# Four-part loading and folding of the up/gate weights, and a new assignment of the first attention unit's PSUM copies between ScalarE and VectorE

A Trainium2 kernel in raw Bass, reviewed for correctness before it was run.

## The reference

~~~python
import numpy as np
import jax
import jax.numpy as jnp
def _softmax(x, axis=-1):
    return jax.nn.softmax(x, axis=axis)
def _gelu(x):
    return jax.nn.gelu(x, approximate=True)
def _silu(x):
    return jax.nn.silu(x)
def _sigmoid(x):
    return jax.nn.sigmoid(x)
def _layernorm(x, axis=-1, eps=1e-05):
    m = jnp.mean(x, axis=axis, keepdims=True)
    v = jnp.var(x, axis=axis, keepdims=True)
    return (x - m) / jnp.sqrt(v + eps)
def _scatter_add(tgt, idx, src, axis=0):
    return tgt.at[idx].add(src)
def _segment_sum(src, seg, n):
    return jax.ops.segment_sum(src, seg, n)
kernel_name = 'mk_recurrent_d1_jaxref_r8_0072ec'
def setup_inputs(seed: int=0):
    np.random.seed(seed)
    _w = jnp.asarray
    def _L0_attn_setup():
        import jax, jax.numpy as jnp
        import numpy as np
        B, T, D, H = (2, 256, 256, 16)
        DH = D // H
        ROPE_BASE = 10000.0
        def _rope(x, cos, sin):
            x0 = x[..., 0::2]
            x1 = x[..., 1::2]
            r0 = cos * x0 - sin * x1
            r1 = sin * x0 + cos * x1
            return jnp.stack((r0, r1), axis=-1).reshape(x.shape)
        key = jax.random.key(seed)
        ks = jax.random.split(key, 5)
        s = D ** (-0.5)
        return {'X': jax.random.normal(ks[0], (B, T, D), dtype=jnp.float32), 'Wq': jax.random.normal(ks[1], (D, D), dtype=jnp.float32) * s, 'Wk': jax.random.normal(ks[2], (D, D), dtype=jnp.float32) * s, 'Wv': jax.random.normal(ks[3], (D, D), dtype=jnp.float32) * s, 'Wo': jax.random.normal(ks[4], (D, D), dtype=jnp.float32) * s}
    _L0_attn_in = _L0_attn_setup()
    def _L0_ffn_setup():
        import jax, jax.numpy as jnp
        import numpy as np
        HIDDEN = 256
        INTER = 1024
        SCALE = 64.0
        def fwht(x):
            orig_shape = x.shape
            n = orig_shape[-1]
            x = x.reshape(-1, n)
            h = 1
            while h < n:
                x = x.reshape(-1, n // (2 * h), 2, h)
                a, b = (x[:, :, 0, :], x[:, :, 1, :])
                x = jnp.stack([a + b, a - b], axis=2).reshape(-1, n)
                h *= 2
            return (x / jnp.sqrt(jnp.asarray(n, x.dtype))).reshape(orig_shape)
        key = jax.random.key(seed)
        ks = jax.random.split(key, 8)
        inp = jax.random.normal(ks[0], (4, 256, HIDDEN), dtype=jnp.float32)
        SU_ug = jnp.where(jax.random.bernoulli(ks[1], 0.5, (HIDDEN,)), 1.0, -1.0).astype(jnp.float32)
        SU_dp = jnp.where(jax.random.bernoulli(ks[2], 0.5, (INTER,)), 1.0, -1.0).astype(jnp.float32)
        Wscale_ug = jax.random.uniform(ks[3], (2 * INTER,), jnp.float32, 0.5, 1.5)
        Wscale_dp = jax.random.uniform(ks[4], (HIDDEN,), jnp.float32, 0.5, 1.5)
        W_up = jax.random.normal(ks[5], (INTER, HIDDEN), dtype=jnp.float32) * 0.02
        W_gate = jax.random.normal(ks[6], (INTER, HIDDEN), dtype=jnp.float32) * 0.02
        W_down = jax.random.normal(ks[7], (HIDDEN, INTER), dtype=jnp.float32) * 0.02
        return {'input': inp, 'SU_ug': SU_ug, 'SU_dp': SU_dp, 'Wscale_ug': Wscale_ug, 'Wscale_dp': Wscale_dp, 'W_up': W_up, 'W_gate': W_gate, 'W_down': W_down}
    _L0_ffn_in = _L0_ffn_setup()
    _d = {'L0_attn_X': _L0_attn_in['X'], 'L0_attn_Wq': _L0_attn_in['Wq'], 'L0_attn_Wk': _L0_attn_in['Wk'], 'L0_attn_Wv': _L0_attn_in['Wv'], 'L0_attn_Wo': _L0_attn_in['Wo'], 'L0_ffn_SU_ug': _L0_ffn_in['SU_ug'], 'L0_ffn_SU_dp': _L0_ffn_in['SU_dp'], 'L0_ffn_Wscale_ug': _L0_ffn_in['Wscale_ug'], 'L0_ffn_Wscale_dp': _L0_ffn_in['Wscale_dp'], 'L0_ffn_W_up': _L0_ffn_in['W_up'], 'L0_ffn_W_gate': _L0_ffn_in['W_gate'], 'L0_ffn_W_down': _L0_ffn_in['W_down']}
    _x0 = _d['L0_attn_X']
    _d['L0_attn_X'] = jax.random.normal(jax.random.fold_in(jax.random.key(seed), 1), (4, 1024, 256), dtype=_x0.dtype)
    del _x0
    return _d
def reference(L0_attn_X, L0_attn_Wq, L0_attn_Wk, L0_attn_Wv, L0_attn_Wo, L0_ffn_SU_ug, L0_ffn_SU_dp, L0_ffn_Wscale_ug, L0_ffn_Wscale_dp, L0_ffn_W_up, L0_ffn_W_gate, L0_ffn_W_down):
    def _L0_attn_ref(X, Wq, Wk, Wv, Wo):
        import jax, jax.numpy as jnp
        import numpy as np
        B, T, D, H = (2, 256, 256, 16)
        DH = D // H
        ROPE_BASE = 10000.0
        def _rope(x, cos, sin):
            x0 = x[..., 0::2]
            x1 = x[..., 1::2]
            r0 = cos * x0 - sin * x1
            r1 = sin * x0 + cos * x1
            return jnp.stack((r0, r1), axis=-1).reshape(x.shape)
        b, t, d = X.shape
        Q = X @ Wq.T
        K = X @ Wk.T
        V = X @ Wv.T
        Qh = Q.reshape(b, t, H, DH).transpose(0, 2, 1, 3)
        Kh = K.reshape(b, t, H, DH).transpose(0, 2, 1, 3)
        Vh = V.reshape(b, t, H, DH).transpose(0, 2, 1, 3)
        theta = ROPE_BASE ** (-2.0 * jnp.arange(DH // 2, dtype=jnp.float32) / DH)
        angles = jnp.arange(t, dtype=jnp.float32)[:, None] * theta[None, :]
        cos = jnp.cos(angles).astype(X.dtype)
        sin = jnp.sin(angles).astype(X.dtype)
        Qr = _rope(Qh, cos, sin)
        Kr = _rope(Kh, cos, sin)
        scores = jnp.einsum('bhqd,bhkd->bhqk', Qr, Kr) * DH ** (-0.5)
        causal = jnp.triu(jnp.ones((t, t), dtype=bool), 1)
        scores = jnp.where(causal, jnp.finfo(scores.dtype).min, scores)
        pattern = jax.nn.softmax(scores, axis=-1)
        heads = jnp.einsum('bhqk,bhkd->bqhd', pattern, Vh).reshape(b, t, d)
        return heads @ Wo.T
    def _L0_ffn_ref(input, SU_ug, SU_dp, Wscale_ug, Wscale_dp, W_up, W_gate, W_down):
        import jax, jax.numpy as jnp
        import numpy as np
        HIDDEN = 256
        INTER = 1024
        SCALE = 64.0
        def fwht(x):
            orig_shape = x.shape
            n = orig_shape[-1]
            x = x.reshape(-1, n)
            h = 1
            while h < n:
                x = x.reshape(-1, n // (2 * h), 2, h)
                a, b = (x[:, :, 0, :], x[:, :, 1, :])
                x = jnp.stack([a + b, a - b], axis=2).reshape(-1, n)
                h *= 2
            return (x / jnp.sqrt(jnp.asarray(n, x.dtype))).reshape(orig_shape)
        n = SU_ug.shape[0]
        x = input.reshape(-1, n)
        x = fwht(x * SU_ug) / SCALE
        x_up = x @ W_up.T * (Wscale_ug[:INTER] * SCALE)
        x_gate = x @ W_gate.T * (Wscale_ug[INTER:] * SCALE)
        x = jax.nn.silu(x_gate) * x_up
        x = fwht(x * SU_dp) / SCALE
        x = x @ W_down.T * (Wscale_dp * SCALE)
        return x.reshape(input.shape)
    x = L0_attn_X
    xn = _layernorm(x, axis=-1)
    s = _L0_attn_ref(xn, L0_attn_Wq, L0_attn_Wk, L0_attn_Wv, L0_attn_Wo)
    g = _silu(_L0_ffn_ref(xn, L0_ffn_SU_ug, L0_ffn_SU_dp, L0_ffn_Wscale_ug, L0_ffn_Wscale_dp, L0_ffn_W_up, L0_ffn_W_gate, L0_ffn_W_down))
    x = x + s * g
    return x
_drawn_inputs = setup_inputs
def setup_inputs(seed=0):
    import zlib
    import numpy as np
    out = dict(_drawn_inputs(seed))
    spreads = {}
    factors = {}
    for name, (base, spread) in spreads.items():
        noise = np.random.default_rng([zlib.crc32(name.encode()), seed]).standard_normal(out[name].shape)
        drawn = base * np.exp(spread * noise) if base else spread * noise
        out[name] = jnp.asarray(drawn.astype(out[name].dtype))
    for name, factor in factors.items():
        out[name] = (out[name] * factor).astype(out[name].dtype)
    return out
~~~

## The kernel before

This version passed the check below.

Parts that the change does not touch are left out, as marked.

~~~python
import concourse.bass as bass
from concourse import mybir
from contextlib import ExitStack
F32 = mybir.dt.float32
F32R = mybir.dt.float32r
BF16 = mybir.dt.bfloat16
ALU = mybir.AluOpType
ACT = mybir.ActivationFunctionType
AX = mybir.AxisListType
P = 128
B, T, D, H, DH = 4, 1024, 256, 16, 16
INTER = 1024
SCALE = DH ** -0.5
EPS = 1e-5
CH = 512
NTOK = B * T
NCHUNK = NTOK // CH
TPC = CH // P
DC = D // P
IB = INTER // P
TB = T // P
HG = 4
NG = H // HG
NU = B * NG
NPAIR = HG // 2
SLOT = 64
NEG = -1.0e30
# ... lines 28 to 59 left out
class SlotOperands:
    def __init__(self, nc, ctx, scr):
        sb = lambda name, shape, dt=F32: ctx.enter_context(nc.sbuf_tensor(name, shape, dt))
        sem = lambda name, ahead=0: Sem(ctx.enter_context(nc.semaphore(name)), ahead)
# ... lines 64 to 101 left out
def ffn_block(nc, ps, io, scr, first_unit):
    x_d = io["x"].rearrange("(c t p) d -> c p t d", t=TPC, p=P)
    ctx = ExitStack()
    with ctx:
        sb = lambda name, shape, dt=F32: ctx.enter_context(nc.sbuf_tensor(name, shape, dt))
        sem = lambda name, ahead=0: Sem(ctx.enter_context(nc.semaphore(name)), ahead)
# ... lines 108 to 115 left out
        wqkv_lo = sb("wqkv_lo", [P, DC, 3 * D], F32R)
        wug_hi = sb("wug_hi", [P, DC, 2 * INTER], F32R)
        wug_lo = sb("wug_lo", [P, DC, 2 * INTER], F32R)
        wd_hi = sb("wd_hi", [P, IB, D], F32R)
        wd_lo = sb("wd_lo", [P, IB, D], F32R)
# ... lines 121 to 130 left out
        NHB = 4
# ... lines 132 to 141 left out
        dve_chain = ctx.enter_context(nc.semaphore("dve_chain"))
# ... lines 143 to 153 left out
        def take_xh(act, n, par):
            xt_ok.wait(act, n + 1)
            xh_ok.by(act.copy(xh[par][:, :, :], ps[:, 6:8, :]))
        def variances(dve, ch, n, par, nth):
            x_in[par].wait(dve, 16 * (nth + 1))
# ... lines 159 to 175 left out
        def first_chunk(what, eng):
            if what == "load":
                load_x(eng, 0, 0)
            elif what == "rsqrt":
                rsqrt(eng, 1)
            elif what == "normalise":
                ch = Chain(eng, dve_chain)
                variances(eng, ch, 0, 0, 0)
                normalise(eng, 0, 0)
            elif what == "transposes":
                transposes(eng, 0, 0)
            elif what == "hi":
                take_xh(eng, 0, 0)
            elif what == "lo":
                take_xl(eng, 0, 0)
        raw = ExitStack()
        rsb = lambda name, shape, dt=F32: raw.enter_context(nc.sbuf_tensor(name, shape, dt))
# ... lines 193 to 250 left out
        def _(pe):
# ... lines 252 to 255 left out
            def project(c, par, t):
                n = TPC * c + t
                rot_read.wait(pe, n)
                v_ok.wait(pe, n)
                tok = slice(t * P, (t + 1) * P)
                for bank, cols in ((6, slice(0, 2 * D)), (7, slice(2 * D, 3 * D))):
                    last = split_product(ps[:, bank, 0:cols.stop - cols.start],
                                         [(a[:, d, tok], w[:, d, cols]) for d in range(DC)
                                          for a, w in ((xh[par], wqkv_hi), (xh[par], wqkv_lo), (xl[par], wqkv_hi))])
                qkv_ok.by(last)
            def up_gate(c, par, ib):
                n = IB * c + ib
                hid_ok.wait(pe, n - 1)
                for k in range(2):
                    cols = slice(k * INTER + ib * P, k * INTER + (ib + 1) * P)
                    last = split_product(ps[:, 2 * (ib % 2) + k, :],
                                         [(w[:, d, cols], a[:, d, :]) for d in range(DC)
                                          for w, a in ((wug_hi, xh[par]), (wug_hi, xl[par]), (wug_lo, xh[par]))])
                gu_ok.by(last)
            def down(c, ib):
# ... lines 276 to 281 left out
                for o in range(DC):
                    cols = slice(o * P, (o + 1) * P)
                    for k, (w, h) in enumerate(((wd_hi, hid_hi), (wd_hi, hid_lo), (wd_lo, hid_hi))):
                        last = pe.matmul(ps[:, 4 + o, :], w[:, ib, cols], h[:, r, :],
                                         start=(ib == 0 and k == 0), stop=(ib == IB - 1 and k == 2))
                down_ok.by(last)
            with pe.Fori(0, NCHUNK // 2) as it:
# ... lines 289 to 311 left out
        def _(act):
            v_ok.give(act)
            y_ok.give(act)
            def take_v(c, par, t):
                qkv_ok.wait(act, TPC * c + t + 1)
                if t == 0:
                    qkv_out[par].wait(act, 16 * (c - par))
                v_ok.by(act.copy(qkv[par][:, :, t, 2 * HG * DH:],
                                 ps[:, 7, 0:D].rearrange("p (g n) -> p g n", g=NG)))
            with act.Fori(0, NCHUNK // 2) as it:
                for par in range(2):
                    c = it * 2 + par
                    for ib in range(IB):
# ... lines 325 to 329 left out
                        down_ok.wait(act, n - NHB + 1)
                        hh_ok.by(act.copy(hid_hi[:, ib % NHB, :], hid[:, ib % 2, :]))
                        if ib == 1:
                            take_v(c, par, 0)
# ... lines 334 to 345 left out
        def _(dve):
# ... lines 347 to 352 left out
            def rotate(c, par, t):
# ... lines 354 to 362 left out
                    s = sins[:, :, k].rearrange("p (one d) -> p one d", one=1).to_broadcast([P, 2 * H, DH // 2])
                    last = dve.tensor_tensor(b_out[:, :, :, k], pairs[:, :, :, 1 - k], s, op=ALU.mult)
                rot_read.by(last)
                rot_read.wait(dve, TPC * c + t + 1)
                if t == 0:
                    qkv_out[par].wait(dve, 16 * (c - par))
                for k in range(2):
                    half = slice(k * H, (k + 1) * H)
                    dst = qkv[par][:, :, t, k * HG * DH:(k + 1) * HG * DH]
                    last = dve.tensor_tensor(dst,
                                             rot_a[:, half, :].rearrange("p (g h) d -> p g (h d)", g=NG),
                                             rot_b[:, half, :].rearrange("p (g h) d -> p g (h d)", g=NG), op=ALU.add)
                rot_ok.by(last)
            with dve.Fori(0, NCHUNK // 2) as it:
                ch.enter(it, 4)
                for par in range(2):
                    c = it * 2 + par
                    for ib in range(IB):
                        n = IB * c + ib
                        gu_ok.wait(dve, n + 1)
                        silu_ok.wait(dve, n + 1)
                        hid_ok.by(dve.scalar_tensor_tensor(hid[:, ib % 2, :], ps[:, 2 * (ib % 2), :],
                                                           ws_ug[:, ib:ib + 1], silu[:, ib % 2, :], ALU.mult, ALU.mult))
                        hh_ok.wait(dve, n + 1)
                        hid_ok.wait(dve, n + 1)
                        hl_ok.by(dve.tensor_tensor(hid_lo[:, ib % NHB, :], hid[:, ib % 2, :],
                                                   hid_hi[:, ib % NHB, :].bitcast(F32), op=ALU.subtract))
                        if ib == 1:
                            rotate(c, par, 0)
                        if ib == 2:
                            variances(dve, ch, c + 1, 1 - par, it + par)
                        if ib == 3:
                            rotate(c, par, 1)
                            normalise(dve, c + 1, 1 - par)
                        if ib == 5:
                            take_xl(dve, c + 1, 1 - par)
                    rotate(c, par, 2)
                    rotate(c, par, 3)
            ch.leave(NCHUNK // 2)
            first_unit.split_lo(dve, 0)
def prep_weights(nc, ps, io, sb, ident, had, cos_sin, scales, su_ug, su_dp,
                 wqkv_hi, wqkv_lo, wug_hi, wug_lo, wd_hi, wd_lo, minus_half, first_chunk):
    ctx = ExitStack()
    with ctx:
        sem = lambda name: Sem(ctx.enter_context(nc.semaphore(name)))
        wqkv = sb("wqkv_raw", [P, DC, 3 * D])
        wug = sb("wug_raw", [P, DC, 2 * INTER])
        wug_f = sb("wug_fold", [P, DC, 2 * INTER])
        wd = sb("wd_raw", [P, 2, IB, D])
        su_ug_s = sb("su_ug_s", [P, DC])
        su_dp_s = sb("su_dp_s", [P, IB])
        small_in, qkv_in, d_in = sem("small_in"), sem("qkv_in"), sem("d_in")
        late_in = sem("late_in")
        ug_in = [sem(f"ug_in{i}") for i in range(2)]
        ones_ok, ident_ok = sem("ones_ok"), sem("ident_ok")
        scale_ok = sem("scale_ok")
        ug_fold, d_fold = sem("ug_fold"), sem("d_fold")
        wq_hi = sem("wq_hi")
        prod, hi_ok, lo_ok = sem("prod"), sem("hi_ok"), sem("lo_ok")
        wq_lo = sem("wq_lo")
        NUG = DC * 2 * INTER // CH
        ND = IB * D // CH
        BANKS = 6
        HALF = INTER
        UG = [(o, k) for half in range(2) for o in range(DC) for k in range(half * HALF // CH, (half + 1) * HALF // CH)]
        block = ctx.enter_context(nc.Block())
        @block.sync
        def _(eng):
            small_in.by(eng.dma_start(had[:, :], io["had"]), 16)
            small_in.by(eng.dma_start(scales[:, :], io["scales"]), 16)
            src = io["wug"].rearrange("(c p) n -> p c n", p=P)
            for i in range(2):
                cols = slice(i * HALF, (i + 1) * HALF)
                ug_in[i].by(eng.dma_start(wug[:, :, cols], src[:, :, cols]), 16)
            first_chunk("load", eng)
            qkv_in.by(eng.dma_start(wqkv[:, :, :], io["wqkv"].rearrange("(c p) n -> p c n", p=P)), 16)
            late_in.by(eng.dma_start(cos_sin[:, :, :, :], io["cos_sin"]), 16)
            late_in.wait(eng, 16)
        @block.scalar
        def _(act):
            d_in.by(act.dma_start(wd[:, 0], io["wd"].rearrange("(c p) n -> p c n", p=P)), 16)
            scale_ok.wait(act, 2)
            for n in range(NUG + ND):
                prod.wait(act, n + 1)
                bank = ps[:, n % BANKS, :]
                if n == NUG:
                    qkv_in.wait(act, 16)
                    wq_hi.by(act.copy(wqkv_hi[:, :, :], wqkv[:, :, :]))
                    first_chunk("hi", act)
                if n < NUG:
                    o, cols = UG[n][0], slice(UG[n][1] * CH, (UG[n][1] + 1) * CH)
                    last = act.mul(wug_hi[:, o, cols], bank, su_ug_s[:, o:o + 1])
                else:
                    for k in range(CH // D):
                        ib = (n - NUG) * (CH // D) + k
                        last = act.mul(wd_hi[:, ib, :], bank[:, k * D:(k + 1) * D], su_dp_s[:, ib:ib + 1])
                hi_ok.by(last)
        @block.gpsimd
        def _(eng):
            ones_ok.by(eng.memset(ident[:, :], 0.0))
            eng.memset(minus_half[:, :], -0.5)
            ones_ok.wait(eng, 1)
            ident_ok.by(eng.affine_select(out=ident[:, :], in_=ident[:, :], compare_op=ALU.not_equal, fill=1.0, base=0,
                                          pattern=[[-1, P]], channel_multiplier=1))
            d_in.wait(eng, 16)
            for stage in range(3):
                step = 1 << stage
                if stage:
                    d_fold.wait(eng, stage)
                src, dst = (wd[:, i].rearrange("p (a two b) n -> p a two b n", two=2, b=step)
                            for i in (stage % 2, 1 - stage % 2))
                for o, op in ((0, ALU.add), (1, ALU.subtract)):
                    last = eng.tensor_tensor(dst[:, :, o], src[:, :, 0], src[:, :, 1], op=op)
                d_fold.by(last)
                if stage == 1:
                    first_chunk("rsqrt", eng)
        @block.tensor
        def _(pe):
            small_in.wait(pe, 16 * 2)
            for n in range(NUG + ND):
                if n == NUG:
                    ident_ok.wait(pe, 1)
                    first_chunk("transposes", pe)
                if n >= BANKS:
                    lo_ok.wait(pe, n - BANKS + 1)
                if n < NUG:
                    o, k = UG[n]
                    ug_fold.wait(pe, n // (HALF // CH) + 1)
                    rhs = wug_f[:, o, k * CH:(k + 1) * CH]
                else:
                    d_fold.wait(pe, 3)
                    k = (n - NUG) * (CH // D)
                    rhs = wd[:, 1, k:k + CH // D, :]
                prod.by(pe.matmul(ps[:, n % BANKS, :], had[:, :], rhs, start=True, stop=True))
        @block.vector
        def _(dve):
            small_in.wait(dve, 16 * 2)
            scale_ok.by(dve.tensor_scalar_mul(su_ug_s[:, :], su_ug[:, :], float(D) ** -0.5))
            scale_ok.by(dve.tensor_scalar_mul(su_dp_s[:, :], su_dp[:, :], float(INTER) ** -0.5))
            for i in range(2):
                ug_in[i].wait(dve, 16)
                cols = slice(i * HALF, (i + 1) * HALF)
                for o, op in ((0, ALU.add), (1, ALU.subtract)):
                    ug_fold.by(dve.tensor_tensor(wug_f[:, o, cols], wug[:, 0, cols], wug[:, 1, cols], op=op))
            for n in range(NUG + ND):
                hi_ok.wait(dve, n + 1)
                bank = ps[:, n % BANKS, :]
                if n == NUG:
                    wq_hi.wait(dve, 1)
                    dve.tensor_tensor(wqkv_lo[:, :, :], wqkv[:, :, :], wqkv_hi[:, :, :].bitcast(F32), op=ALU.subtract)
                    first_chunk("lo", dve)
                if n == NUG // 2:
                    first_chunk("normalise", dve)
                if n < NUG:
                    o, cols = UG[n][0], slice(UG[n][1] * CH, (UG[n][1] + 1) * CH)
                    last = dve.scalar_tensor_tensor(wug_lo[:, o, cols], bank, su_ug_s[:, o:o + 1],
                                                    wug_hi[:, o, cols].bitcast(F32), ALU.mult, ALU.subtract)
                else:
                    for k in range(CH // D):
                        ib = (n - NUG) * (CH // D) + k
                        last = dve.scalar_tensor_tensor(wd_lo[:, ib, :], bank[:, k * D:(k + 1) * D],
                                                        su_dp_s[:, ib:ib + 1], wd_hi[:, ib, :].bitcast(F32),
                                                        ALU.mult, ALU.subtract)
                lo_ok.by(last)
class OutputOperands:
    RING = 4
    def __init__(self, nc, ctx, io, scr):
        sb = lambda name, shape, dt=F32: ctx.enter_context(nc.sbuf_tensor(name, shape, dt))
        sem = lambda name, ahead=0: Sem(ctx.enter_context(nc.semaphore(name)), ahead)
        self.heads = sb("heads_in", [P, self.RING, TPC, D])
        self.gate = sb("gate_in", [P, NCHUNK, DC, CH])
        self.xt = sb("xt_in", [P, NCHUNK, DC, CH])
        self.o_nat = [sb(f"o_nat{c}", [P, TPC, HG * DH]) for c in range(T // CH)]
        self.wo = sb("wo_raw", [P, DC, D])
        self.wo_hi = sb("wo_hi", [P, DC, D], F32R)
        self.wo_lo = sb("wo_lo", [P, DC, D], F32R)
        self.o_out = [sem(f"o_out{c}", 16) for c in range(T // CH)]
        self.wo_in, self.wo_ok = sem("wo_in"), sem("wo_ok")
        self.heads_in = [sem(f"heads_in{r}") for r in range(self.RING)]
        self.more_in = sem("more_in")
        self.heads_d, self.gate_d, self.wo_d = scr["heads"], scr["gate"], io["wo"].rearrange("(c p) n -> p c n", p=P)
        self.xt_d = io["xt"].rearrange("(o p) (c n) -> c p o n", p=P, n=CH)
    def load_heads(self, eng, c, r):
        self.heads_in[r].by(eng.dma_start(self.heads[:, r], self.heads_d[c].rearrange("p t g n -> p t (g n)")), 16)
    def load_more(self, eng, c):
        self.more_in.by(eng.dma_start(self.gate[:, c], self.gate_d[c].rearrange("o p n -> p o n")), 16)
        self.more_in.by(eng.dma_start(self.xt[:, c], self.xt_d[c]), 16)
def attention_block(nc, ps, scr, first_unit, shared):
    QC = T // CH
    STEPS = [(c, j) for c in range(QC) for j in range(TPC * (c + 1))]
    NS = len(STEPS)
    LAG = 2
    RING = 3
    first = lambda c, j: max(0, P * j - CH * c)
    diagonal = lambda c, j: P * j >= CH * c
    TILES = []
# ... lines 559 to 563 left out
    NT = len(TILES)
    A_TILES = sum(i < TPC for i, _, _, _ in TILES)
    assert NT % 2 == 0
    PER_STEP = [0,3,5,5,4,4,4,4,4,3,1,1]
    FILLS = TB // 2
    ACT_TAKES_K = {1}
    by_act = lambda n: (n % 2 == 0) != (n // 2 in ACT_TAKES_K)
    assert sum(PER_STEP) == NT
    PIECE = [sum(PER_STEP[:s]) for s in range(NS + 1)]
    HEAD = LAG
    ctx = ExitStack()
    with ctx:
        sb = lambda name, shape, dt=F32: ctx.enter_context(nc.sbuf_tensor(name, shape, dt))
        sem = lambda name, ahead=0: Sem(ctx.enter_context(nc.semaphore(name)), ahead)
# ... lines 578 to 606 left out
        S_BANK, PV_BANK = 0, 4
        WORK = (5, 6, 7)
        order = []
        for s in range(NS):
            order += [(s, "t", 2 * s), (s, "t", 2 * s + 1)] * (s < FILLS)
            tiles = [(s, "m", k) for k in range(PIECE[s], PIECE[s + 1])]
            order += tiles[:2] + [(s, "r", 1)] * (s == 1) + tiles[2:]
            order += [(s, "r", 0)] * (s == 5) + [(s, "o", 0)] * (s == 7) + [(s, "o", 1)] * (s == 1)
        turns = {what[1:]: WORK[n % len(WORK)] for n, what in enumerate(order)}
        NDIAG = sum(diagonal(*s) for s in STEPS)
        block = ctx.enter_context(nc.Block())
        def units(eng, step, window=lambda u, par, it, nxt: None, end=lambda: None):
            for s in range(HEAD):
                step(0, 0, s, True, True, False)
            def steps(u, par, it, left):
                window(u, par, it, left > 0)
                for s in range(HEAD, NS):
                    step(u, par, s, left > 0, left > 1, True)
                if left > 0:
                    for s in range(HEAD):
                        step(u + 1, 1 - par, s, left > 1, left > 2, True)
            with eng.Fori(0, NU // 2 - 1) as it:
                for par in range(2):
# ... lines 630 to 632 left out
            end()
        def take(eng, copy, v, par, n):
            f, cols = n // 2, slice(n // 2 * 2 * P, (n // 2 + 1) * 2 * P)
            t_ok.wait(eng, 2 * FILLS * v + n + 1)
            if n % 2:
                last = copy(k_t[par][:, :, cols], ps[:, turns["t", n], :].rearrange("p (x n) -> p x n", x=NPAIR))
            else:
                for e in range(2):
                    half = slice(SLOT * e, SLOT * (e + 1))
                    last = copy(q_t[par][half, e, :, cols],
                                ps[half, turns["t", n], :].rearrange("p (x n) -> p x n", x=NPAIR))
            (t_act if by_act(n) else t_dve).by(last)
        def takes(of_act, f):
            return [n for n in (2 * f, 2 * f + 1) if by_act(n) == of_act]
        @block.sync
        def _(eng):
            for s in (*row_in, *o_out):
                s.give(eng)
            def load(v, b, g):
                if not isinstance(v, int) or v > 0:
                    hi_ok.wait(eng, v)
                    lo_ok.wait(eng, v)
# ... lines 655 to 670 left out
            def window(u, par, it, nxt):
                if not isinstance(u, int):
                    load(u + 2, (it + 1) // 2, ((it + 1) % 2) * 2 + par)
                    if par == 0:
# ... lines 675 to 686 left out
            RING = shared.RING
            units(eng, lambda *a: None, window)
        @block.gpsimd
        def _(eng):
            def make_hi(v):
                loaded_ok.wait(eng, 16 * (v + 1))
                t_ok.wait_apart(eng, 2 * FILLS * v, passed)
                first_unit.split_hi(eng)
            def take_v(v, par):
# ... lines 696 to 719 left out
        def _(pe):
            free = {bank: [] for bank in WORK}
            def claim(bank, reader, *more):
                waits = {}
                for s, base, n in (*free[bank], *more):
                    if s not in waits or waits[s][1] < n:
                        waits[s] = (base, n)
                for s, (base, n) in waits.items():
                    s.wait(pe, base + n)
                free[bank] = [reader]
            def to_rows(v, n):
                f, of_k = n // 2, n % 2
                bank = turns["t", n]
                more = [(hi_ok, v, 1), (lo_ok, v, 1)] if n == 0 else []
                claim(bank, (t_act if by_act(n) else t_dve, FILLS * v, f + 1), *more)
                for p in range(NPAIR):
                    for t in range(2):
# ... lines 737 to 740 left out
            def max_tile(v, par, k):
# ... lines 742 to 744 left out
                if k == 0 or TILES[k - 1][0] < i:
                    more = [(t_act, FILLS * v, i // 2 + 1), (t_dve, FILLS * v, i // 2 + 1)]
                claim(bank, (tile_read, NT * v, k + 1), *more)
                masked = part == i // TPC
                if w == P:
                    pe.matmul(ps[:, bank, 0:len(heads) * w], ident_b[:, :], mask[:, 0:len(heads), :],
                              start=True, stop=False)
                for n, h in enumerate(heads):
                    alone = not masked or (w == P and n == len(heads) - 1)
                    last = pe.matmul(ps[:, bank, n * w:(n + 1) * w], q_t[par][:, h % 2, h // 2, i * P:(i + 1) * P],
                                     k_t[par][:, h // 2, part * CH:part * CH + w], start=w > P, stop=alone)
                    if masked and w > P:
                        last = pe.matmul(ps[:, bank, (n + 1) * w - P:(n + 1) * w], ident_b[:, :], mask[:, 0, :],
                                         start=False, stop=True)
                tile_ok.by(last)
            def max_rows(v, c):
# ... lines 761 to 765 left out
            def scores(u, par, s, p):
                c, j = STEPS[s]
                exp_ok.wait(pe, NPAIR * (NS * u + s - 1) + p + 1)
                if j == 0 and p == 0:
                    row_in[c].wait(pe, 16 * HG * (u + 1))
                q0 = CH * c + first(c, j)
                for e in range(2):
                    last = pe.matmul(ps[:, S_BANK + 2 * p + e, 0:CH - first(c, j)],
                                     k_t[par][:, p, j * P:(j + 1) * P],
                                     q_t[par][:, e, p, q0:(c + 1) * CH], start=True, stop=True)
                st_ok.by(last)
            def weigh(u, par, s):
# ... lines 778 to 792 left out
            def to_tokens(u, c):
# ... lines 794 to 797 left out
                ot_ok.by(last)
            for _, kind, n in order:
                if kind == "t":
                    to_rows(0, n)
                elif kind == "m":
                    max_tile(0, 0, n)
                elif (kind, n) == ("r", 0):
                    max_rows(0, 0)
            zeros_ok.wait(pe, 2)
            def step(u, par, s, nxt, nxt2, prev):
                v, vpar = u + 1, 1 - par
                tiles = list(range(PIECE[s], PIECE[s + 1])) if nxt else []
                if nxt and s < FILLS:
                    to_rows(v, 2 * s)
                    to_rows(v, 2 * s + 1)
                if s == 1 and prev:
                    weigh(u - 1, vpar, NS - 1)
                scores(u, par, s, 0)
# ... lines 816 to 820 left out
                if s == 1:
                    max_rows(u, 1)
                for k in tiles[2:3]:
                    max_tile(v, vpar, k)
                if s >= LAG:
                    weigh(u, par, s - LAG)
                elif s == 0 and prev:
                    weigh(u - 1, vpar, NS - 2)
                for k in tiles[3:]:
                    max_tile(v, vpar, k)
                if nxt and s == 5:
                    max_rows(v, 0)
                if s == 7:
                    to_tokens(u, 0)
                if s == 1 and prev:
                    to_tokens(u - 1, 1)
                elif s == 1:
                    claim(turns["o", 1], (o_ok, QC * u, 0))
            def window(u, par, it, nxt):
                if not nxt:
                    return
                for s, kind, n in order:
                    if s < HEAD:
                        free[turns[kind, n]] = [{
                            "t": (t_act if by_act(n) else t_dve, FILLS * (u + 1), n // 2 + 1),
                            "m": (tile_read, NT * (u + 1), n + 1),
                            "r": (mt_read, QC * u, 2),
                            "o": (o_ok, QC * u, 0)}[kind]]
            def end():
                for s in range(NS - LAG, NS):
                    weigh(NU - 1, 1, s)
                to_tokens(NU - 1, 1)
            units(pe, step, window, end)
        @block.scalar
        def _(act):
            exp_ok.give(act)
            o_read.give(act)
            t_act.give(act)
            def take_max(v, c):
                mt_ok.wait(act, QC * v + c + 1)
                row_in[c].wait(act, 16 * HG * v)
                mt_read.by(act.mul(shift[c][:, :], ps[0:TPC * HG, turns["r", c], 0:P], -1.0))
            def exponentials(u, par, s, p):
                c, j = STEPS[s]
                w = CH - first(c, j)
                st_ok.wait(act, NPAIR * (NS * u + s) + p + 1)
                pv_ok.wait(act, NS * u + s - RING + 1)
                bank = S_BANK + 2 * p
                exp_ok.by(act.activation(probs[:, (NS * par + s) % RING, p, :, 0:w], ps[:, bank:bank + 2, 0:w],
                                         ACT.Exp, scale=SCALE))
            def take_o(u, c):
                pv_ok.wait(act, NS * u + (TPC if c == 0 else NS))
                o_read.by(act.copy(o_raw[c][:, :], ps[:, PV_BANK, :]))
            for f in range(FILLS):
                for n in takes(True, f):
                    take(act, act.copy, 0, 0, n)
            shared.wo_in.wait(act, 16)
            shared.wo_ok.by(act.copy(shared.wo_hi[:, :, :], shared.wo[:, :, :]))
            take_max(0, 0)
            def step(u, par, s, nxt, nxt2, prev):
                v, vpar = u + 1, 1 - par
                if nxt and s < FILLS:
                    for n in takes(True, s):
                        take(act, act.copy, v, vpar, n)
                exponentials(u, par, s, 0)
                if s == 1 and prev:
                    take_o(u - 1, 1)
                exponentials(u, par, s, 1)
                if s == 1:
                    take_max(u, 1)
                if nxt and s == 5:
                    take_max(v, 0)
                if s == 5:
                    take_o(u, 0)
            units(act, step, end=lambda: take_o(NU - 1, 1))
        @block.vector
        def _(dve):
            for s in (tile_read, pv_ok, t_dve, o_ok):
                s.give(dve)
            def read_tile(v, k):
                i, part, w, heads = TILES[k]
                tile_ok.wait(dve, NT * v + k + 1)
                n = len(heads)
                tile_read.by(dve.tensor_reduce(maxes[:, part, i, heads[0]:heads[-1] + 1],
                                               ps[:, turns["m", k], 0:n * w].rearrange("p (h k) -> p h k", h=n),
                                               axis=AX.X, op=ALU.max))
            def both_parts(v):
                tile_read.wait(dve, NT * (v + 1))
                maxb_ok.by(dve.tensor_tensor(maxes_b[:, :, :], maxes[:, 0, TPC:, :], maxes[:, 1, TPC:, :], op=ALU.max))
            def normalise(u, c):
                ot_ok.wait(dve, QC * u + c + 1)
                rows = ps[:, turns["o", c], :].rearrange("p (t h d) -> p t h d", t=TPC, d=2 * DH)
                inv = o_inv[:, c]
                inv_ok.by(dve.reciprocal(inv, rows[:, :, :, DH]))
                inv_ok.wait(dve, QC * u + c + 1)
                o_out[c].wait(dve, 16 * u)
                o_ok.by(dve.tensor_tensor(o_nat[c][:, :, :].rearrange("p t (h d) -> p t h d", d=DH), rows[:, :, :, 0:DH],
                                          inv.rearrange("p t (h one) -> p t h one", one=1)
                                          .to_broadcast([P, TPC, HG, DH]), op=ALU.mult))
            for _, kind, n in order:
                if kind == "m":
                    read_tile(0, n)
                elif kind == "t" and not by_act(n):
                    take(dve, dve.tensor_copy, 0, 0, n)
            both_parts(0)
            first_unit.split_lo(dve, 1)
            shared.wo_ok.wait(dve, 1)
            shared.wo_ok.by(dve.tensor_tensor(shared.wo_lo[:, :, :], shared.wo[:, :, :],
                                              shared.wo_hi[:, :, :].bitcast(F32), op=ALU.subtract))
            def step(u, par, s, nxt, nxt2, prev):
                v = u + 1
                if nxt and s < FILLS:
                    for n in takes(False, s):
                        take(dve, dve.tensor_copy, v, 1 - par, n)
                if s == 8:
                    normalise(u, 0)
                if nxt:
                    for k in range(PIECE[s], PIECE[s + 1]):
                        read_tile(v, k)
                    if s == NS - 1:
                        both_parts(v)
                if s == 1 and prev:
                    normalise(u - 1, 1)
                if nxt2 and s == 9:
                    first_unit.split_lo(dve, v + 1)
            units(dve, step, end=lambda: normalise(NU - 1, 1))
def output_block(nc, ps, io, ident, shared):
    out_d = io["out"].rearrange("(o p) (c n) -> c p o n", p=P, n=CH)
    RING, QC = shared.RING, T // CH
    ctx = ExitStack()
    with ctx:
        sb = lambda name, shape, dt=F32: ctx.enter_context(nc.sbuf_tensor(name, shape, dt))
        sem = lambda name, ahead=0: Sem(ctx.enter_context(nc.semaphore(name)), ahead)
        o_hi = [sb(f"o_hi{i}", [P, DC, CH], F32R) for i in range(2)]
        o_lo = [sb(f"o_lo{i}", [P, DC, CH], F32R) for i in range(2)]
        prod = [sb(f"prod_sb{i}", [P, DC, CH]) for i in range(2)]
        res = [sb(f"res{i}", [P, DC, CH]) for i in range(2)]
        passed = sem("o_passed")
        t_ok, hi_ok, lo_ok = sem("o_t_ok"), sem("o_hi_ok", 2), sem("o_lo_ok", 2)
        s_ok = sem("s_ok", 2)
        gated = sem("gated", 2)
        res_ok = sem("res_ok", 2)
        res_out = [sem(f"res_out{i}", 16) for i in range(2)]
        block = ctx.enter_context(nc.Block())
        def chunks(eng, body):
            last = NCHUNK // RING - 1
            with eng.Fori(0, last) as it:
                for r in range(RING):
                    body(it * RING + r, r % 2, r, it, True, True)
            for r in range(RING):
                body(last * RING + r, r % 2, r, last, r < RING - 1, False)
        @block.sync
        def _(eng):
            for s in res_out:
                s.give(eng)
            def body(c, par, r, it, nxt, more):
                res_ok.wait_apart(eng, c + 1, passed)
# ... lines 978 to 990 left out
        def _(pe):
# ... lines 992 to 1000 left out
            def body(c, par, r, it, nxt, more):
# ... lines 1002 to 1006 left out
                for o in range(DC):
                    cols = slice(o * P, (o + 1) * P)
                    terms = [(w[:, d, cols], a[:, d, :]) for d in range(DC)
                             for w, a in ((shared.wo_hi, o_hi[par]), (shared.wo_lo, o_hi[par]),
                                          (shared.wo_hi, o_lo[par]))]
# ... lines 1012 to 1017 left out
        def _(act):
            hi_ok.give(act)
            def high(c, par):
                t_ok.wait(act, c + 1)
                s_ok.wait(act, c - 1)
                hi_ok.by(act.copy(o_hi[par][:, :, :], ps[:, 2 * par:2 * par + 2, :]))
            def body(c, par, r, it, nxt, more):
                if more:
# ... lines 1026 to 1050 left out
def build(nc, io):
    scr = {
        "qkv": nc.dram_tensor("scr_qkv", (B, NG, P, TB, 3 * HG * DH), F32).ap(),
        "gate": nc.dram_tensor("scr_gate", (NCHUNK, DC, P, CH), F32).ap(),
        "heads": nc.dram_tensor("scr_heads", (NCHUNK, P, TPC, NG, HG * DH), F32).ap(),
    }
    with nc.psum_tensor("ps", [P, 8, CH], F32) as ps:
# ... lines 1058 to 1063 left out
def kernel(L0_attn_X, L0_attn_Wq, L0_attn_Wk, L0_attn_Wv, L0_attn_Wo, L0_ffn_SU_ug, L0_ffn_SU_dp,
# ... lines 1065 to 1092 left out
    io = {n: nc.dram_tensor("in_" + n, a.shape, mybir.dt.from_np(a.dtype), kind="ExternalInput").ap()
          for n, a in arrays.items()}
    io["out"] = nc.dram_tensor("out_t", (D, NTOK), F32, kind="ExternalOutput").ap()
# ... lines 1096 to 1099 left out
~~~

## The change

The weight preparation now fetches and folds the up/gate matrix in four column parts instead of two, so the first fold and the first Hadamard products start after a smaller DMA. In the attention prologue, ScalarE copies all eight transposed operand groups of unit 0 out of PSUM. VectorE is left free to reduce the max tiles that pace the prologue. Later units keep the existing split between the two engines.

~~~diff
--- before.py
+++ after.py
@@ -412,9 +412,10 @@
         su_ug_s = sb("su_ug_s", [P, DC])
         su_dp_s = sb("su_dp_s", [P, IB])
         small_in, qkv_in, d_in = sem("small_in"), sem("qkv_in"), sem("d_in")
         late_in = sem("late_in")
-        ug_in = [sem(f"ug_in{i}") for i in range(2)]
+        PARTS = 4
+        ug_in = [sem(f"ug_in{i}") for i in range(PARTS)]
         ones_ok, ident_ok = sem("ones_ok"), sem("ident_ok")
         scale_ok = sem("scale_ok")
         ug_fold, d_fold = sem("ug_fold"), sem("d_fold")
         wq_hi = sem("wq_hi")
@@ -422,18 +423,18 @@
         wq_lo = sem("wq_lo")
         NUG = DC * 2 * INTER // CH
         ND = IB * D // CH
         BANKS = 6
-        HALF = INTER
-        UG = [(o, k) for half in range(2) for o in range(DC) for k in range(half * HALF // CH, (half + 1) * HALF // CH)]
+        PART = 2 * INTER // PARTS
+        UG = [(o, k) for i in range(PARTS) for o in range(DC) for k in range(i * PART // CH, (i + 1) * PART // CH)]
         block = ctx.enter_context(nc.Block())
         @block.sync
         def _(eng):
             small_in.by(eng.dma_start(had[:, :], io["had"]), 16)
             small_in.by(eng.dma_start(scales[:, :], io["scales"]), 16)
             src = io["wug"].rearrange("(c p) n -> p c n", p=P)
-            for i in range(2):
-                cols = slice(i * HALF, (i + 1) * HALF)
+            for i in range(PARTS):
+                cols = slice(i * PART, (i + 1) * PART)
                 ug_in[i].by(eng.dma_start(wug[:, :, cols], src[:, :, cols]), 16)
             first_chunk("load", eng)
             qkv_in.by(eng.dma_start(wqkv[:, :, :], io["wqkv"].rearrange("(c p) n -> p c n", p=P)), 16)
             late_in.by(eng.dma_start(cos_sin[:, :, :, :], io["cos_sin"]), 16)
@@ -486,9 +487,9 @@
                 if n >= BANKS:
                     lo_ok.wait(pe, n - BANKS + 1)
                 if n < NUG:
                     o, k = UG[n]
-                    ug_fold.wait(pe, n // (HALF // CH) + 1)
+                    ug_fold.wait(pe, n // (PART // CH) + 1)
                     rhs = wug_f[:, o, k * CH:(k + 1) * CH]
                 else:
                     d_fold.wait(pe, 3)
                     k = (n - NUG) * (CH // D)
@@ -498,11 +499,11 @@
         def _(dve):
             small_in.wait(dve, 16 * 2)
             scale_ok.by(dve.tensor_scalar_mul(su_ug_s[:, :], su_ug[:, :], float(D) ** -0.5))
             scale_ok.by(dve.tensor_scalar_mul(su_dp_s[:, :], su_dp[:, :], float(INTER) ** -0.5))
-            for i in range(2):
+            for i in range(PARTS):
                 ug_in[i].wait(dve, 16)
-                cols = slice(i * HALF, (i + 1) * HALF)
+                cols = slice(i * PART, (i + 1) * PART)
                 for o, op in ((0, ALU.add), (1, ALU.subtract)):
                     ug_fold.by(dve.tensor_tensor(wug_f[:, o, cols], wug[:, 0, cols], wug[:, 1, cols], op=op))
             for n in range(NUG + ND):
                 hi_ok.wait(dve, n + 1)
@@ -870,11 +871,10 @@
                                          ACT.Exp, scale=SCALE))
             def take_o(u, c):
                 pv_ok.wait(act, NS * u + (TPC if c == 0 else NS))
                 o_read.by(act.copy(o_raw[c][:, :], ps[:, PV_BANK, :]))
-            for f in range(FILLS):
-                for n in takes(True, f):
-                    take(act, act.copy, 0, 0, n)
+            for n in range(2 * FILLS):
+                take(act, act.copy, 0, 0, n)
             shared.wo_in.wait(act, 16)
             shared.wo_ok.by(act.copy(shared.wo_hi[:, :, :], shared.wo[:, :, :]))
             take_max(0, 0)
             def step(u, par, s, nxt, nxt2, prev):
@@ -919,10 +919,8 @@
                                           .to_broadcast([P, TPC, HG, DH]), op=ALU.mult))
             for _, kind, n in order:
                 if kind == "m":
                     read_tile(0, n)
-                elif kind == "t" and not by_act(n):
-                    take(dve, dve.tensor_copy, 0, 0, n)
             both_parts(0)
             first_unit.split_lo(dve, 1)
             shared.wo_ok.wait(dve, 1)
             shared.wo_ok.by(dve.tensor_tensor(shared.wo_lo[:, :, :], shared.wo[:, :, :],
~~~

## The check

The check is the build for the chip, then a run in the instruction-level simulator with its race detector on. The run must end, and the outputs must be finite and agree with the reference within bounds. The ways it can end:

A. it passes
B. a data race: two accesses to the same memory (SBUF, PSUM or DRAM) that nothing orders, a PSUM bank conflict among them
C. a semaphore race: a wait that different increments can meet, or an increment or clear that is not ordered with a wait and can change what the wait sees
D. deadlock or hang: instructions wait on each other for ever, whether the build finds the cycle, the simulator stops, or the run times out
E. NaN or inf turns up in an output or on the way
F. wrong values: finite, but they differ from the reference by more than the check allows
G. a read of memory that was never written or still holds another tile's data, or an access out of bounds
H. the build refuses the kernel: no space, an operand or instruction that the hardware rules do not allow, or a check of the builder such as low-precision accumulation
I. the chip stops the program with an error

## The review, before the run

**Weight parts.** `PART = 2 * INTER // PARTS` is 512, equal to `CH`. `UG` becomes (0,0),(1,0),(0,1),(1,1)… with 8 entries, and `NUG` is 8.
- VectorE increments `ug_fold` in the order part, then `o`, so fold n is increment n+1. PE waits `n // (PART // CH) + 1`, which is n+1 and exact.
- Each part has its own `ug_in[i]`, raised by one DMA and waited for at 16. No partial count can satisfy that wait.
- `wug_f` slices are disjoint per (o, part). The hi and lo passes index the same `UG[n]`.
- The `lo_ok` bank recycling, `wq_hi`, `first_chunk` and the `d_fold` count of 3 do not depend on the number of parts.
- Two more semaphores are needed, and nothing suggests the limit is near. No SBUF is added.

**First-unit copies: data and counts.** `FILLS` is 4, so n runs over 0..7. `by_act` holds for 0, 3, 4, 6; the others are 1, 2, 5, 7.
- ScalarE now takes n in ascending order. `t_act` reaches 1..4 at n = 0, 3, 4, 6, and `t_dve` reaches 1..4 at n = 1, 2, 5, 7. These match `f + 1` in `to_rows`.
- `max_tile` waits for both semaphores at `i // 2 + 1`, so PE never reads `q_t` or `k_t` early.
- A work bank is rewritten only after `claim` waits for its reader. A late VectorE reduction and a ScalarE copy therefore cannot share a bank unordered.
- `act.copy` already handled both branches of `take` (n = 0 and n = 3), so layout and dtype are not new.
- Deadlock: ScalarE's copies need only `t_ok`. PE's claims need ScalarE copies and VectorE tile reads, and VectorE needs only `tile_ok`. There is no cycle. `wo_in` and `take_max(0, 0)` still follow the copies.
- `split_lo(dve, 1)` formerly followed VectorE's own `t_ok` waits. It should still be ordered, because it must read unit 1's hi part. GpSimd makes that part after `t_ok.wait_apart(eng, 2 * FILLS * v, passed)`.
- VectorE's unit 1 increments of `t_dve` come after all four by ScalarE. PE waits for count 4 at the tiles with i = 6 before it issues unit 1's transposes.

**Least trusted place: who increments `t_dve`.** `take` still ends with `(t_act if by_act(n) else t_dve).by(last)`. For n = 1, 2, 5, 7 of unit 0 ScalarE now increments `t_dve`.

VectorE opens its block with `for s in (tile_read, pv_ok, t_dve, o_ok): s.give(dve)`, which adds the initial credit, call it A. Previously the credit and all later increments were in VectorE program order. The Trainium skill's architecture page says engines run in parallel and synchronise only through semaphores, so the order must now come from elsewhere.

No other path supplies it. PE's first transposes wait for `hi_ok` and `lo_ok` of unit 0, whose lo half is made at the end of the previous block. ScalarE's copies wait only for `t_ok`. Transposes 0, 1, 2 use banks 5, 6, 7 with no earlier reader, and transpose 3 waits only for `t_act`. So ScalarE's increments for n = 1 and n = 2 are concurrent with the credit.

PE's first wait on `t_dve` is at max tile 0, which reuses bank 6, with value A+1. Either the credit or the copy's increment can be the one that completes it. With A = 1, the two copies alone reach 2 without the credit. The data would still be right, but the semaphore history is ambiguous, which a race detector may refuse.

The contrast is `pv_ok`, also credited by VectorE. ScalarE's early exponentials wait on it, which appears to place the credit before any later PE increment.

Two things could save the change: a zero credit on `t_dve` (its declaration is not shown), or a detector that accepts unordered increments when every one of them is needed.

**Numerics.** The same values are copied by another engine, so no drift is expected.

Chances: A 0.40, B 0.04, C 0.49, D 0.02, E 0.01, F 0.01, G 0.01, H 0.02, I 0.00.
Forecast: C

## The result

The version failed with a semaphore race.

~~~text
SemaphoreRace: PE (I-2113) waits for semaphore $161 t_dve >= 2, which can be met by DVE (I-4622) (incremented it to 1), Activation (I-3978) (incremented it to 2) and also by Activation (I-3978) (incremented it to 2), Activation (I-3981) (incremented it to 3): on hardware the wait may pass after either.
~~~

## The repair

A later version passed the same check. Against the failing version:

~~~diff
--- before.py
+++ after.py
@@ -851,18 +851,19 @@
                 for s in range(NS - LAG, NS):
                     weigh(NU - 1, 1, s)
                 to_tokens(NU - 1, 1)
             units(pe, step, window, end)
         @block.scalar
         def _(act):
             exp_ok.give(act)
             o_read.give(act)
             t_act.give(act)
+            t_dve.give(act)
             def take_max(v, c):
                 mt_ok.wait(act, QC * v + c + 1)
                 row_in[c].wait(act, 16 * HG * v)
                 mt_read.by(act.mul(shift[c][:, :], ps[0:TPC * HG, turns["r", c], 0:P], -1.0))
             def exponentials(u, par, s, p):
                 c, j = STEPS[s]
                 w = CH - first(c, j)
                 st_ok.wait(act, NPAIR * (NS * u + s) + p + 1)
                 pv_ok.wait(act, NS * u + s - RING + 1)
@@ -889,19 +890,19 @@
                 if s == 1:
                     take_max(u, 1)
                 if nxt and s == 5:
                     take_max(v, 0)
                 if s == 5:
                     take_o(u, 0)
             units(act, step, end=lambda: take_o(NU - 1, 1))
         @block.vector
         def _(dve):
-            for s in (tile_read, pv_ok, t_dve, o_ok):
+            for s in (tile_read, pv_ok, o_ok):
                 s.give(dve)
             def read_tile(v, k):
                 i, part, w, heads = TILES[k]
                 tile_ok.wait(dve, NT * v + k + 1)
                 n = len(heads)
                 tile_read.by(dve.tensor_reduce(maxes[:, part, i, heads[0]:heads[-1] + 1],
                                                ps[:, turns["m", k], 0:n * w].rearrange("p (h k) -> p h k", h=n),
                                                axis=AX.X, op=ALU.max))
             def both_parts(v):
~~~

## Which parts matter

Each of these was run through the same check:

- only the part of the repair at lines 860 to 860 (from `def take_max(v, c):`) of the failing version: failed with a semaphore race, as before
- only the part of the repair at lines 898 to 898 (from `for s in (tile_read, pv_ok, t_dve, o_ok):`) of the failing version: deadlocked ("DeadlockException: Deadlock detected! / simulate(): machine quiescent with 24 timeline(s) still parked — deadlock: /   core 0 I-1518: parked on SemWait { wait: SyncWait { sync_type: semaphore, id: 166, ant_name: Some("mt_read"), wait_mode: sem_ge_imm, wait_value: Some(1), wait_reg: None }, receive_overhead_ns: 0 }")

## Why

The fault is a credit that stayed on one engine while the increments it precedes moved to another. In the failing version ScalarE runs `for n in range(2 * FILLS): take(act, act.copy, 0, 0, n)`. `take` still ends with `(t_act if by_act(n) else t_dve).by(last)`. `by_act` is false for n = 1, 2, 5, 7, so ScalarE makes unit 0's four increments of `t_dve`. The initial credit is still VectorE's: `for s in (tile_read, pv_ok, t_dve, o_ok): s.give(dve)`.

Nothing orders that credit with ScalarE's first copies. In `order` the first entries are t0, t1, t2, t3, then tiles 0 and 1, on banks 5, 6, 7, 5, 6, 7. Transposes 0 to 2 find no earlier reader of their banks, and transpose 3 claims bank 5 through `t_act`. ScalarE can therefore copy n = 0 to 3 before VectorE has given its credit.

Tile 0 claims bank 6, whose reader is `(t_dve, 0, 1)`. With a credit of 1 that is `t_dve >= 2`, the value in the message. Two sets of increments meet it:
- the VectorE credit (to 1) and ScalarE's first increment, I-3978 (to 2);
- ScalarE's first two increments alone, I-3978 and I-3981, which by the loop are those for n = 1 and n = 2.

The message lists these two sets. It names no tile; tile 0 is the first claim that waits on `t_dve`, and its arithmetic gives 2. The contents of `TILES` and the body of `Sem` are left out.

The repair moves the credit: `t_dve.give(act)` is added before ScalarE's copies, and `t_dve` leaves VectorE's list. Credit and unit 0 increments then stand in one program order, so value 2 can only be the credit followed by the copy of n = 1. VectorE's own increments start with unit 1. Their transposes come after PE's unit 0 claims, which wait for all four ScalarE increments. This makes the order definite; it does not merely hide the report.

The parts show that both halves are needed.
- **Only the added ScalarE credit:** VectorE's credit remains, still unordered, and the semaphore race stays. The count is also one too high, so the two credits alone could make 2 before any copy had finished. That consequence is arithmetic; the run reported only the race.
- **Only the removal:** every wait on `t_dve` is one increment short. Tile 0's wait for 2 is met late, by n = 1 and n = 2. Tile 1 claims bank 7, whose reader is `(t_dve, 0, 2)`, so it waits for 3. The third increment is ScalarE's copy of n = 5, which needs PE's transpose 5. On PE, transposes 4 and 5 come after tile 1. PE thus waits at tile 1 for ScalarE, and ScalarE waits for a transpose that stands later in PE's stream. The printed `mt_read` wait fits as a consequence: `mt_read` is raised in `take_max(0, 0)`, which follows all eight copies. The engine that parks there is not printed.

The four-part load and fold, the `UG` order and the `ug_fold` waits have nothing to do with the fault: the repair leaves them as they are, and that version passes. Dropping VectorE's branch in the prologue is harmless once the credit has moved. Restoring the old split of the copies should also remove the race (not run on this version).

## On a chip

By the count, this wait does no harm on a chip. The credit is only 1, so `t_dve >= 2` needs at least one ScalarE increment; the page "PSUM — Partial Sum Buffer" of the Trainium skill calls ScalarE's queue strict FIFO, so the first one is the copy of n = 1, and the same count covers the later thresholds. This rests on the code and that page, not on a chip run; the checker objects because the increments that meet the wait are not fixed.

## The review in hindsight

The forecast was right. The deciding step was to ask who increments `t_dve` after the move, and to set that against the unchanged line `for s in (tile_read, pv_ok, t_dve, o_ok): s.give(dve)`. The review then walked banks 5, 6 and 7 to show that nothing delays ScalarE's n = 1 and n = 2, and found the wait at tile 0 with value A+1. "With A = 1, the two copies alone reach 2 without the credit" is the tool's message in advance.

One flaw helped to keep the chance of A at 0.40. The review allowed for "a detector that accepts unordered increments when every one of them is needed". Its own count had just shown that with a credit of 1 the credit is not needed at that wait, so this escape was already closed. Only the doubt about the size of the credit was left, and that declaration is not printed.

## What to carry to other kernels

When a copy moves from one engine to another, follow the semaphore it raises, and look for the initial credit as well as the waits. If credit and increments come from different engines with nothing ordering them, test whether the increments alone can reach a wait's value; if they can, and the credit can stand in for one of them, two different sets meet it. Move the credit with the first incrementer, adding and removing in one step, and check that any other engine's increments are ordered after it: here the addition alone still raced, and the removal alone deadlocked.
